# A change to a kernel

A Trainium2 kernel in Tile for eight cores. Each change is traced through the code before it is run; then its result is given, and at the end why.

## The inputs

From the reference program:

~~~python
kernel_name = 'mk_hybrid_d1_jaxref_r4_0f58e4'
~~~

The reference program's inputs, by name, type and shape, before any split over the cores:

~~~text
L0_attn_a_x: bfloat16 [32, 512, 256]
L0_attn_a_ln1_g: bfloat16 [256]
L0_attn_a_ln1_b: bfloat16 [256]
L0_attn_a_w_qkv: bfloat16 [256, 768]
L0_attn_a_b_qkv: bfloat16 [768]
L0_attn_a_w_out: bfloat16 [256, 256]
L0_attn_a_b_out: bfloat16 [256]
L0_attn_a_ln2_g: bfloat16 [256]
L0_attn_a_ln2_b: bfloat16 [256]
L0_attn_a_w1: bfloat16 [256, 1024]
L0_attn_a_b1: bfloat16 [1024]
L0_attn_a_w2: bfloat16 [1024, 256]
L0_attn_a_b2: bfloat16 [256]
L0_attn_b_Wq: bfloat16 [256, 256]
L0_attn_b_bq: bfloat16 [256]
L0_attn_b_Wk: bfloat16 [256, 256]
L0_attn_b_bk: bfloat16 [256]
L0_attn_b_Wv: bfloat16 [256, 256]
L0_attn_b_bv: bfloat16 [256]
L0_attn_b_Wo: bfloat16 [256, 256]
L0_attn_b_bo: bfloat16 [256]
L0_ffn_expert_embeddings: bfloat16 [8, 256]
L0_ffn_first_linear: bfloat16 [8, 512, 256]
L0_ffn_second_linear: bfloat16 [8, 256, 512]
~~~

## The kernel

This version passes the check below. Parts that the changes do not touch are left out, as marked.

~~~python
import numpy as np
import ml_dtypes
from concourse import mybir
import concourse.bass as bass
from concourse.libnrt import CoreAddress, get_dma_mask_from_physical, logical_to_physical_core_id
BF = mybir.dt.bfloat16
F32 = mybir.dt.float32
U32 = mybir.dt.uint32
I32 = mybir.dt.int32
ACT = mybir.ActivationFunctionType
ALU = mybir.AluOpType
AX = mybir.AxisListType
EPS = 1e-5
G8 = [list(range(8))]
CAP = 2048.0
def input_shard_spec():
    return {}
def _consts():
    bf = ml_dtypes.bfloat16
    i = np.arange(128)
    ident = np.eye(128, dtype=np.float32).astype(bf)
    tri = (i[:, None] <= i[None, :]).astype(np.float32).astype(bf)
# ... lines 23 to 50 left out
    def g(r, k):
        return 8 * k + (r if k % 2 == 0 else 7 - r)
# ... lines 53 to 60 left out
    return dict(ident=ident, tri=tri, cmask=cmask, alibi=alibi, gm=gm,
                small=np.concatenate([hma, hmb, qcb, blk], 1))
def bc(ap, n, axis):
    v = ap.unsqueeze(axis)
    shp = list(v.shape)
    shp[axis] = n
    return v.broadcast_to(shp)
def kernel(tc, ins, outs):
    nc = tc.nc
    out = outs[0]
    I = {k[3:]: v[tuple(slice(None) for _ in v.shape)] for k, v in ins.items()}
    C = _consts()
    D = {k: nc.inline_tensor(v, "cst_" + k) for k, v in C.items()}
    pid = nc.partition_id()
    from contextlib import ExitStack
    es = ExitStack()
    with es:
# ... lines 78 to 87 left out
        def mmt(shape, dt=F32):
            return pmm.tile(shape, dt, name="mm", tag="mm")
        def sct():
            return psc.tile([128, 2, 512], F32, name="sc", tag="sc")
        def act_(shape, dt=F32):
            return pmm.tile(shape, dt, name="ac", tag="mm")
        def pot(shape, dt=F32):
            return ppo.tile(shape, dt, name="po", tag="po")
        xin = t1.tile([128, 16, 256], BF, name="xin", tag="xin")
        engs = [nc.sync, nc.scalar]
        def xload(k):
            off = (pid + 8 * k) if k % 2 == 0 else (8 * k + 7 - pid)
            nc.sync.dma_start(out=xin[:, 4 * k:4 * k + 4, :],
                              in_=I["attn_a_x"][bass.ds(off, 1), :, :].rearrange("a (t p) c -> p (a t) c", p=128))
        def load(name, shape, src, eng=nc.sync, dt=BF):
            t = wp.tile(shape, dt, name=name)
            eng.dma_start(out=t[:], in_=src)
            return t
        xload(0)
        ident = load("ident", [128, 128], D["ident"][:, :], eng=nc.scalar)
        colsb = wp.tile([128, 32], BF, name="colsb")
        nc.vector.memset(colsb[:], 0.0)
        ncol = [0]
        def colload(src, n, eng=nc.scalar):
            c0 = ncol[0]
            ncol[0] += n
            eng.dma_start(out=colsb[:, c0:c0 + n], in_=src.rearrange("(k p) -> p k", p=128))
            return c0
        cols = wp.tile([128, 32], F32, name="cols")
# ... lines 117 to 139 left out
        hmq = wp.tile([128, 8, 64], BF, name="hmq")
        nc.vector.tensor_copy(hmq[:], bc(small[:, 0:8], 64, 2))
        hmb, qcb = small[:, 8:12], small[:, 12:13]
        blk = wp.tile([128, 4], BF, name="blk")
        nc.vector.tensor_copy(blk[:], small[:, 13:17])
        gfl = wp.tile([128, 8], F32, name="gfl")
        nc.vector.memset(gfl[:], 0.0)
        gfi = wp.tile([128, 14], I32, name="gfi")
        bva = wp.tile([128, 256], BF, name="bva")
        nc.sync.dma_start(out=bva[:], in_=bc(I["attn_a_b_qkv"][512:768], 128, 0))
        brow = wp.tile([128, 3, 256], BF, name="brow")
        nc.gpsimd.memset(brow[:], 0.0)
        nc.sync.dma_start(out=brow[0:1, 0, :], in_=bc(I["attn_a_b_out"], 1, 0))
        nc.sync.dma_start(out=brow[0:1, 1, :], in_=bc(I["attn_a_b2"], 1, 0))
        nc.sync.dma_start(out=brow[0:1, 2, :], in_=bc(I["attn_b_bo"], 1, 0))
        ones = wp.tile([128, 128], BF, name="ones")
        nc.vector.memset(ones[:], 1.0)
        wo_a = wp.tile([128, 2, 256], BF, name="wo_a")
# ... lines 158 to 164 left out
        gmt = wp.tile([128, 48], F32, name="gmt")
        nc.sync.dma_start(out=gmt[:], in_=D["gm"][bass.ds(pid, 1), :].broadcast_to([128, 48]))
        econ = wp.tile([128, 4], F32, name="econ")
        nc.vector.memset(econ[:], 2.718281828459045)
        mhalf = wp.tile([128, 4], F32, name="mhalf")
        nc.vector.memset(mhalf[:], -0.5)
        iot = wp.tile([128, 8], F32, name="iot")
        nc.gpsimd.iota(iot[:], pattern=[[1, 8]], base=0, channel_multiplier=0, allow_small_or_imprecise_dtypes=True)
        X = wp.tile([128, 16, 256], F32, name="X")
        W1T = wp.tile([128, 8, 2, 512], BF, name="W1T")
        W2T = wp.tile([128, 8, 4, 256], BF, name="W2T")
        embT = wp.tile([128, 2, 8], BF, name="embT")
        wv_b = wp.tile([128, 2, 256], BF, name="wv_b")
        wo_b = wp.tile([128, 2, 256], BF, name="wo_b")
        qadd = wp.tile([128, 4], F32, name="qadd")
        SA, SB = 352, 160
        NA, NB = 8 * SA, 8 * SB
        xs = [[nc.dram_tensor("moe_xs%d%d" % (i, j), [n, 256], BF, kind="Internal") for j, n in enumerate((NA, NB))] for i in range(2)]
        ys = [[nc.dram_tensor("moe_ys%d%d" % (i, j), [n, 256], BF, kind="Internal") for j, n in enumerate((NA, NB))] for i in range(2)]
        hs = [[nc.dram_tensor("moe_hs%d%d" % (i, j), [512, 256], BF, kind="Internal") for j in range(4)] for i in range(2)]
        def late_consts():
            pe_ = mmt([128, 2, 8], BF)
            for kc in range(2):
                nc.tensor.transpose(pe_[:, kc, :], embn[:, kc * 128:(kc + 1) * 128], ident[0:8, 0:8])
            nc.vector.tensor_copy(embT[:], pe_[:])
            zt = wp.tile([128, 256], BF, name="zt")
            nc.gpsimd.memset(zt[:], 0.0)
            for i in range(2):
                for j, n in enumerate((NA, NB)):
                    nc.sync.dma_start(out=xs[i][j].rearrange("(p j) c -> p j c", p=128), in_=bc(zt[:], n // 128, 1))
            yield
        KQ = []
        def b_consts():
            kq = t1.tile([128, 8, 512], BF, name="kq", tag="xin")
# ... lines 199 to 203 left out
            nc.sync.dma_start(out=kadd, in_=D["alibi"][:, :, :])
            nc.gpsimd.memset(kq[:, 0:4, :], 0.0)
            for i, nm in enumerate(("Wq", "Wk")):
                ws = t2.tile([128, 2, 256], BF, name="ws", tag="yt")
                nc.sync.dma_start(out=ws[:], in_=I["attn_b_" + nm].rearrange("(k p) n -> p k n", p=128))
                for kc in range(2):
                    nc.gpsimd.tensor_copy(wqk[:, i, kc, :, 0:16], ws[:, kc, :].rearrange("p (h d) -> p h d", d=16))
                yield
            for g in range(4):
                nc.gpsimd.tensor_scalar(kadd[:, g, :], kadd[:, g, :], cols[:, c_bk + g:c_bk + g + 1], None, op0=ALU.add)
                yield
            nc.vector.tensor_scalar(qadd[:], cols[:, c_bq:c_bq + 4], qcb, None, op0=ALU.add)
# ... lines 216 to 219 left out
            bvr = wp.tile([128, 256], BF, name="bvr")
            nc.gpsimd.memset(bvr[:], 0.0)
            blo = wp.tile([1, 256], BF, name="blo")
            nc.vector.tensor_copy(bvr[0:1, :], pb[:])
# ... lines 224 to 228 left out
        def prep_expert(e):
            s1 = t2.tile([128, 4, 256], BF, name="s1", tag="xg")
            nc.sync.dma_start(out=s1[:], in_=I["ffn_first_linear"][e].rearrange("(c p) h -> p c h", p=128))
            s2 = t2.tile([128, 2, 512], BF, name="s2", tag="yt")
# ... lines 233 to 245 left out
        def weave(main, n_main, *chains, lead=0):
            for _ in range(lead):
                next(main, None)
            n_main -= lead
            state = [[sum(n for _, n in c), 0, (x for gen, _ in c for x in gen)] for c in chains]
            for i, _ in enumerate(main):
                for st in state:
                    want = st[0] * (i + 1) // n_main
                    while st[1] < want:
                        if next(st[2], "end") == "end":
                            st[1] = st[0]
                            break
                        st[1] += 1
            alive = [st[2] for st in state]
            while alive:
                alive = [c for c in alive if next(c, "end") != "end"]
        def weave3(*a):
            weave(*a, lead=2)
        def run(*gens):
            for gen in gens:
                for _ in gen:
                    pass
        def stats(src4, tag):
            st = t2.tile([128, 4, 6], F32, name="st" + tag)
            mv = mo4.tile([128, 4, 2], F32, name="mv" + tag)
            for t in range(4):
                nc.vector.bn_stats(st[:, t, :], src4[:, t, :])
                nc.vector.bn_aggr(mv[:, t, :], st[:, t, :])
            return mv
        def rsq(var, tag):
            a = t2.tile([128, 4], F32, name="rs_" + tag)
            r = mo4.tile([128, 4], F32, name="rr_" + tag)
            q = t2.tile([128, 4], F32, name="rq_" + tag)
            nc.vector.tensor_scalar(a[:], var, EPS, None, op0=ALU.add)
            nc.vector.tensor_scalar(r[:].bitcast(I32), a[:].bitcast(I32), -0.5, float(0x5F3759DF), op0=ALU.mult, op1=ALU.add)
            for _ in range(2):
                nc.vector.tensor_mul(q[:], r[:], r[:])
                nc.vector.scalar_tensor_tensor(q[:], q[:], -0.5, a[:], op0=ALU.mult, op1=ALU.mult)
                nc.vector.scalar_tensor_tensor(r[:], q[:], 1.5, r[:], op0=ALU.add, op1=ALU.mult)
            return r
        def rsqp(var, tag):
            r = mo4.tile([128, 4], F32, name="rr_" + tag)
            a = t2.tile([128, 4], F32, name="rs_" + tag)
            nc.vector.tensor_scalar(a[:], var, EPS, None, op0=ALU.add)
            nc.gpsimd.tensor_tensor(r[:], a[:], mhalf[:], op=ALU.pow)
            return r
        def norm(src4, m, r, tag):
            h = t2.tile([128, 4, 256], BF, name="h" + tag)
            for t in range(4):
                nc.vector.tensor_scalar(h[:, t, :], src4[:, t, :], m[:, t:t + 1], r[:, t:t + 1],
                                        op0=ALU.subtract, op1=ALU.mult)
            return h
        def transT(src):
            pt = mmt([128, 2, 512], BF)
            for kc in range(2):
                for t in range(4):
                    nc.tensor.transpose(pt[:, kc, t * 128:(t + 1) * 128], src[:, t, kc * 128:(kc + 1) * 128], ident[:])
            return pt
        def scaled_T(h, gcol, bcol, tag):
            hT = t2.tile([128, 2, 512], BF, name=tag)
            pt = transT(h)
            nc.vector.tensor_scalar(hT[:, 0, :], pt[:, 0, :], cols[:, gcol:gcol + 1], cols[:, bcol:bcol + 1],
                                    op0=ALU.mult, op1=ALU.add)
            nc.scalar.activation(hT[:, 1, :], pt[:, 1, :], ACT.Identity, bias=cols[:, bcol + 1:bcol + 2],
                                 scale=cols[:, gcol + 1:gcol + 2])
            return hT
# ... lines 312 to 315 left out
        def qb_part(s, u):
            QB = t4.tile([128, 2, 2, 8, 64], BF, name="QB", tag="QB")
            for g in range(2):
                q4 = s.qt[:, g, u * 128:u * 128 + 128].rearrange("p (b q) -> p b q", q=64)
                (nc.gpsimd if g else nc.vector).tensor_tensor(QB[:, g], bc(q4, 8, 2), hmq[:].unsqueeze(1).broadcast_to([128, 2, 8, 64]), op=ALU.mult)
            s.QB.append(QB)
        def pre1(k, x=None):
# ... lines 323 to 326 left out
            v2 = t2.tile([128, 4], F32, name="v2")
# ... lines 328 to 330 left out
            s.rr = mo4.tile([128, 4], F32, name="rr")
            nc.vector.tensor_mul(s.rr[:], r1[:], r2[:])
            s.nmr = mo4.tile([128, 4], F32, name="nmr")
            nc.vector.scalar_tensor_tensor(s.nmr[:], mv[:, :, 0], -1.0, r1[:], op0=ALU.mult, op1=ALU.mult)
            yield
        def front1(k):
# ... lines 337 to 341 left out
            s.KT = KT = t2.tile([128, 2, 576], BF, name="KT")
            nc.gpsimd.memset(KT[:, :, 0:64], 0.0)
            s.qt = t2.tile([128, 2, 512], BF, name="qt1")
            s.QB = []
            yield
            s.VA = VA = t2.tile([128, 4, 8, 33], BF, name="VA")
            s.VS = VS = t2.tile([128, 4, 8, 33], BF, name="VS")
            nc.gpsimd.memset(VA[:, :, :, 16], 1.0)
            nc.gpsimd.memset(VS[0:64, 0], 0.0)
            nc.gpsimd.memset(VS[0:64, 0, :, 16], 1.0)
            for t in range(0, 4, 2):
                pv = act_([128, 2, 256])
# ... lines 354 to 357 left out
                bv4 = bva[:].rearrange("p (h r d) -> p r h d", r=2, d=16)
                nc.vector.tensor_tensor(VA[:, t:t + 2, :, 0:16], pv4[:, :, 0], bc(bv4[:, 0], 2, 1), op=ALU.add)
                nc.vector.tensor_tensor(VA[:, t:t + 2, :, 17:33], pv4[:, :, 1], bc(bv4[:, 1], 2, 1), op=ALU.add)
                yield
            nc.sync.dma_start(out=VS[64:128, :], in_=VA[0:64, :])
# ... lines 363 to 379 left out
        def guard1():
            wg = t1.tile([128, 2, 512], BF, name="wg", tag="x2")
            for kc in range(2):
                nc.scalar.activation(wg[:, kc, :], wqkv[:, kc, 0:512], ACT.Identity, scale=cols[:, c_g1 + kc:c_g1 + kc + 1])
            bd = t1.tile([128, 8, 16], BF, name="bd", tag="xn")
            nc.gpsimd.tensor_copy(bd[:], bc(small[:, 0:8], 16, 2))
            bdm = bd[:].rearrange("p h d -> p (h d)")
            pg = act_([128, 4, 128])
# ... lines 388 to 392 left out
            gm_ = t1.tile([128, 4, 128], F32, name="gm_", tag="lo")
            nc.vector.tensor_tensor(gm_[:], pg[:], bc(bdm, 4, 1), op=ALU.mult)
            ra = t2.tile([128, 4], F32, name="ra")
            nc.vector.tensor_reduce(ra[:], gm_[:], axis=AX.X, op=ALU.add, apply_absolute_value=True)
# ... lines 397 to 400 left out
            bb = t2.tile([128, 4], F32, name="bb")
            nc.vector.tensor_tensor(bb[:], pb[:], cols[:, c_qk:c_qk + 4], op=ALU.add)
            b2 = t2.tile([128, 4], BF, name="b2")
# ... lines 404 to 409 left out
            rm = t2.tile([128, 1], BF, name="rm")
# ... lines 411 to 413 left out
            r1 = t2.tile([1, 1], BF, name="r1m")
# ... lines 415 to 418 left out
            s1 = wp.tile([128, 1], F32, name="sc1")
# ... lines 420 to 423 left out
        def cmaskT():
            pt = mmt([64, 128], BF)
            nc.tensor.transpose(pt[:], cmask[:, 0:64], ident[:])
            mT = t2.tile([64, 128], BF, name="mT")
            nc.vector.tensor_copy(mT[:], pt[:])
            return mT
        def safe1(s, b, QB, Pt, mT):
            for g in range(2):
                S = sct()[0:64, :, :].rearrange("p j (h c) -> p (j h) c", c=128)
                for h in range(8):
                    nc.tensor.matmul(S[:, h, :], QB[:, g, b % 2, h, :], s.KT[:, g, b * 64:b * 64 + 128], start=True, stop=True)
                Z = t1.tile([128, 8, 128], F32, name="Z", tag="xn")
                nc.vector.tensor_tensor(Z[0:64], S, bc(mT[:], 8, 1), op=ALU.add)
                m = t2.tile([128, 8], F32, name="m1s")
                nc.vector.tensor_reduce(m[0:64, :], Z[0:64], axis=AX.X, op=ALU.max)
                nc.vector.tensor_tensor(Z[0:64], Z[0:64], bc(m[0:64, :], 128, 2), op=ALU.subtract)
                E = t1.tile([128, 8, 128], BF, name="E1", tag="x2")
                nc.scalar.activation(E[0:64], Z[0:64], ACT.Exp)
# ... lines 442 to 445 left out
        def main1(k, safe=False):
            s = L1[k]
            s.R = R = t2.tile([128, 8, 8, 16], BF, name="Ra")
            mT = cmaskT() if safe else None
            for b in range(8):
                if b in (0, 2):
                    qb_part(s, 2 + b // 2)
                QB = s.QB[b // 2]
                Pt = t2.tile([128, 2, 512], BF, name="Pt", tag="P")
                if safe:
                    safe1(s, b, QB, Pt, mT)
                else:
                    S = sct()
# ... lines 459 to 464 left out
                V = s.VS[:, b // 2] if b % 2 == 0 else s.VA[:, b // 2]
                for hp in range(8):
                    nc.tensor.matmul(po[:, hp, :], Pt[:, hp // 4, (hp % 4) * 128:(hp % 4) * 128 + 128], V[:, hp, :], start=True, stop=True)
                rc = t2.tile([128, 8], F32, name="rca")
                nc.vector.reciprocal(rc[:], po[:, :, 16])
                nc.vector.tensor_tensor(R[0:64, b], po[0:64, :, 0:16], bc(rc[0:64], 16, 2), op=ALU.mult)
                nc.vector.tensor_tensor(R[64:128, b], po[64:128, :, 17:33], bc(rc[64:128], 16, 2), op=ALU.mult)
                yield
        def back1(k):
# ... lines 474 to 479 left out
            OT = t2.tile([128, 2, 512], BF, name="OT")
# ... lines 481 to 483 left out
            x2 = t1.tile([128, 4, 256], F32, name="x2", tag="x2")
# ... lines 485 to 501 left out
            G = [t3.tile([128, 4, 512], BF, name="G", tag="G") for _ in range(2)]
# ... lines 503 to 520 left out
        def front3(k, safe=False):
# ... lines 522 to 527 left out
            hT = t2.tile([128, 2, 512], BF, name="hT")
# ... lines 529 to 532 left out
            s.QK = QK = [t4.tile([128, 4, 512], BF, name="QK", tag="QB") for _ in range(2)]
            s.Vb = Vb = t2.tile([128, 4, 16, 17], BF, name="Vb", tag="VA")
            nc.gpsimd.memset(Vb[:, :, :, 16], 1.0)
            wqk, kadd = KQ
            if not safe:
                s.nm = None
                s.sq = t1.tile([128, 2, 4, 512], BF, name="sq", tag="x2")
            def qk(g):
                pq = mmt([128, 512])
                for kc in range(2):
                    nc.tensor.matmul(pq[:], wqk[:, 0, kc, 4 * g:4 * g + 4, :].rearrange("p h d -> p (h d)"), hT[:, kc, :], start=kc == 0, stop=kc == 1)
                nc.vector.tensor_scalar(QK[0][:, g, :], pq[:], qadd[:, g:g + 1], None, op0=ALU.add)
                pk = mmt([128, 512])
                for kc in range(2):
                    nc.tensor.matmul(pk[:], wqk[:, 1, kc, 4 * g:4 * g + 4, :].rearrange("p h d -> p (h d)"), hT[:, kc, :], start=kc == 0, stop=kc == 1)
                nc.vector.tensor_tensor(QK[1][:, g, :], pk[:], kadd[:, g, :], op=ALU.add)
                if not safe:
                    for i in range(2):
                        nc.vector.tensor_tensor(s.sq[:, i, g, :], QK[i][:, g, :], QK[i][:, g, :], op=ALU.mult)
# ... lines 552 to 568 left out
        def guard3(s, g0, g1):
            if s.nm is None:
                s.nm = t2.tile([128, 16], F32, name="nm")
            n = 4 * (g1 - g0)
            nr = t2.tile([128, 2, 16], BF, name="nr")
# ... lines 574 to 583 left out
            nx = t2.tile([16, 2], F32, name="nx")
            nc.vector.tensor_reduce(nx[0:n, :], pt[:], axis=AX.X, op=ALU.max)
            pw = t2.tile([16, 2], F32, name="pw")
            nc.vector.tensor_mul(pw[0:n, 0:1], nx[0:n, 0:1], nx[0:n, 1:2])
            nc.vector.tensor_scalar(pw[0:n, 1:2].bitcast(I32), pw[0:n, 0:1].bitcast(I32), 0.5, float(0x1FBD1DF5), op0=ALU.mult, op1=ALU.add)
            dg = t2.tile([16, 16], BF, name="dg")
# ... lines 590 to 595 left out
        def mask3(s, g):
            QM = t3.tile([128, 4, 512], BF, name="QM", tag="G")
            for a in range(4):
                nc.vector.tensor_scalar(QM[:, a, :], s.QK[0][:, g, :], hmb[:, a:a + 1], None, op0=ALU.mult)
            s.QM.append(QM)
        def safe3(s, g, a, QM, Pt):
            for q in range(4):
                S = mmt([128, 512])
                nc.tensor.matmul(S[:], QM[:, a, q * 128:(q + 1) * 128], s.QK[1][:, g, :], start=True, stop=True)
                m = t2.tile([128, 1], F32, name="m3s")
                nc.vector.tensor_reduce(m[:], S[:], axis=AX.X, op=ALU.max)
                nc.vector.tensor_scalar(m[:], m[:], -1.0, None, op0=ALU.mult)
                E = t1.tile([128, 512], BF, name="E3", tag="x2")
# ... lines 609 to 613 left out
        def main3(k, safe=False):
            s = L3[k]
            s.Ob = Ob = t2.tile([128, 4, 256], BF, name="Ob", tag="VS")
            s.QM = []
            rs = t2.tile([128, 4, 4, 4], F32, name="rs")
            mask3(s, 0)
            for g in range(4):
                po = pot([128, 4, 4, 17])
                for a in range(4):
                    if a == 2 and g < 3:
                        mask3(s, g + 1)
                    QM = s.QM[g]
                    Pt = t2.tile([128, 4, 512], BF, name="Pb", tag="P")
                    if safe:
                        safe3(s, g, a, QM, Pt)
                    for c in range(0 if safe else 2):
                        S = sct()
# ... lines 631 to 638 left out
                rc = t2.tile([128, 4, 4], F32, name="rcb")
# ... lines 640 to 644 left out
            if not safe:
                lo = t2.tile([128, 1], F32, name="rlo")
                nc.vector.tensor_reduce(lo[:], rs[:].rearrange("p g q a -> p (g q a)"), axis=AX.X, op=ALU.min)
                nc.vector.tensor_scalar(gfl[:, k:k + 1], lo[:], 1e-25, None, op0=ALU.is_lt)
        def back3(k):
            s = L3[k]
            X4 = X[:, 4 * k:4 * k + 4, :]
            pt = transT(s.Ob)
            OT = t2.tile([128, 2, 512], BF, name="OT")
            nc.vector.tensor_copy(OT[:], pt[:])
            yield
            bvr = B3[0]
            for t0 in range(0, 4, 2):
                pj = act_([128, 2, 256])
                for u in range(2):
                    t = t0 + u
                    for kc in range(2):
                        nc.tensor.matmul(pj[:, u], OT[:, kc, t * 128:(t + 1) * 128], wo_b[:, kc, :], start=kc == 0, stop=False)
                    nc.tensor.matmul(pj[:, u], ones[:], bvr[:], start=False, stop=True)
                nc.vector.tensor_tensor(X4[:, t0:t0 + 2, :], pj[:], X4[:, t0:t0 + 2, :], op=ALU.add)
                yield
# ... lines 666 to 668 left out
        def moe_begin(mi, plain=False):
            M = Moe()
            M.plain = plain
            M.mi = mi
            M.cnt = (t1 if plain else mo).tile([128, 4, 8], F32, name="cntp" if plain else "cnt")
            M.wk, M.cum, M.idx, M.oh, M.lpos, M.send = ([None] * 4 for _ in range(6))
            M.wsp = [None] * 4
            M.sc = [[], []]
            M.flb = mo.tile([128, 4], BF, name="flb")
            M.fli = mo.tile([128, 6], I32, name="fli")
            return M
        def route(M, k):
# ... lines 681 to 685 left out
            h = t2.tile([128, 4, 256], BF, name="hm")
            xn = t1.tile([128, 4, 256], F32, name="xn", tag="xn")
            lo = t1.tile([128, 4, 256], BF, name="lo")
# ... lines 689 to 694 left out
            hT = t1.tile([128, 2, 512], BF, name="hTm")
            loT = t1.tile([128, 2, 512], BF, name="loT")
# ... lines 697 to 706 left out
            lg = t2.tile([128, 4, 8], F32, name="lg")
            nc.vector.tensor_copy(lg[:], pl[:])
            yield
            m8 = t2.tile([128, 4, 8], F32, name="m8")
            ix = t2.tile([128, 4, 8], U32, name="ix")
# ... lines 712 to 714 left out
            ixf = t2.tile([128, 4, 2], F32, name="ixf")
            nc.vector.tensor_copy(ixf[:], ix[:, :, 0:2])
            dd = t2.tile([128, 4], F32, name="dd")
            nc.vector.tensor_sub(dd[:], m8[:, :, 1], m8[:, :, 0])
            ee = t2.tile([128, 4], F32, name="ee")
            nc.gpsimd.tensor_tensor(ee[:], econ[:], dd[:], op=ALU.pow)
            oh = mo4.tile([128, 2, 4, 8], F32, name="oh")
# ... lines 722 to 725 left out
            dn = t2.tile([128, 4], F32, name="dn")
            nc.vector.tensor_scalar(dn[:], ee[:], 1.0, None, op0=ALU.add)
            pr = t2.tile([128, 4, 2], F32, name="pr")
            nc.vector.reciprocal(pr[:, :, 0], dn[:])
            nc.vector.tensor_mul(pr[:, :, 1], pr[:, :, 0], ee[:])
            onp = t2.tile([128, 4, 2], F32, name="onp")
            nc.vector.tensor_scalar(onp[:], pr[:], 0.0, None, op0=ALU.is_gt)
            wk = mo4.tile([128, 4, 8], F32, name="wkp" if M.plain else "wk")
            tmp = t2.tile([128, 4, 8], F32, name="tmpw")
# ... lines 735 to 737 left out
            on = t2.tile([128, 4, 8], BF, name="on")
# ... lines 739 to 747 left out
            cum = mo4.tile([128, 4, 8], F32, name="cum")
# ... lines 749 to 755 left out
        def slots(M, k, h, cum, oh, ixf, onp):
            S = SA if k < 2 else SB
            j = 0 if k < 2 else 1
            lc = mo4.tile([128, 4, 8], F32, name="lc")
            if k == 1:
                nc.vector.tensor_tensor(lc[:], cum[:], bc(M.cnt[:, 0, :], 4, 1), op=ALU.add)
            else:
                nc.vector.tensor_copy(lc[:], cum[:])
            M.lpos[k] = lc
            pp = t2.tile([128, 2, 4, 8], F32, name="pp")
            nc.vector.tensor_tensor(pp[:], oh[:], bc(lc[:], 2, 1), op=ALU.mult)
            ps_ = t2.tile([128, 2, 4], F32, name="ps_")
            nc.vector.tensor_reduce(ps_[:], pp[:], axis=AX.X, op=ALU.add)
            inb = mo4.tile([128, 2, 4], F32, name="inb")
            nc.vector.tensor_scalar(inb[:], ps_[:], float(S), None, op0=ALU.is_le)
            nc.vector.tensor_tensor(inb[:], inb[:], onp[:].rearrange("p t s -> p s t"), op=ALU.mult)
            fi = t2.tile([128, 2, 4], F32, name="fi")
            nc.vector.scalar_tensor_tensor(fi[:], ixf[:].rearrange("p t s -> p s t"), float(S), ps_[:], op0=ALU.mult, op1=ALU.add)
            fs = t2.tile([128, 2, 4], F32, name="fs")
            nc.vector.tensor_scalar(fs[:], inb[:], -100000.0, 99999.0, op0=ALU.mult, op1=ALU.add)
            nc.vector.tensor_add(fs[:], fs[:], fi[:])
            si = t2.tile([128, 2, 4], U32, name="si")
# ... lines 778 to 780 left out
            gi = mo4.tile([128, 2, 4], U32, name="gi")
            nc.vector.tensor_copy(gi[:], fi[:])
            M.idx[k] = (gi, inb)
            M.send[k] = (S, j, si, h)
            yield
        def scatter(M, k):
            S, j, si, h = M.send[k]
            for t in range(4):
                for s in range(2):
                    d = nc.gpsimd.indirect_dma_start(xs[M.mi][j][:, :], bass.IndirectOffsetOnAxis(ap=si[:, s, t:t + 1], axis=0),
                                                     h[:, t, :], None, bounds_check=8 * S - 1, oob_is_err=False)
                    for p in M.sc[j]:
                        tc.declare_no_dep(d.ins, p.ins, reason="each slot row is written by one token only")
                    M.sc[j].append(d)
                    yield
        N_S = 8
        N_R = 10
        def gather_counts(M, src, n, name):
            ev = mo.tile([128, 8, n], F32, name=name)
            with tc.collective(replica_groups=G8, shared_outs=[ev[:]], sems=1) as cc:
                (recv,) = cc.sems
                inc = cc.remote_dma_broadcast_einops(ev[:], src, remote_sem=recv, repeat="R p f -> S p R f")
                cc.wait_inc(recv, inc, acquire=[ev[:]])
            return ev
        def live(M, k, ofs):
            cum, wk = M.cum[k], M.wk[k]
            nc.vector.tensor_tensor(cum[:], cum[:], bc(ofs, 4, 1), op=ALU.add)
            nc.vector.tensor_scalar(cum[:], cum[:], CAP, None, op0=ALU.is_le)
            nc.vector.tensor_tensor(wk[:], wk[:], cum[:], op=ALU.mult)
            if k < 3 and not M.plain:
                pp = t2.tile([128, 2, 4, 8], F32, name="pp")
                nc.vector.tensor_tensor(pp[:], M.oh[k][:], bc(wk[:], 2, 1), op=ALU.mult)
                wsp = mo4.tile([128, 2, 4], F32, name="wsp")
                nc.vector.tensor_reduce(wsp[:], pp[:], axis=AX.X, op=ALU.add)
# ... lines 815 to 817 left out
                fl = t2.tile([128, 1], F32, name="fl")
                nc.vector.tensor_reduce(fl[:], wk[:].rearrange("p t e -> p (t e)"), axis=AX.X, op=ALU.max)
                nc.vector.tensor_scalar(M.flb[:, k:k + 1], fl[:], 0.0, None, op0=ALU.is_gt)
        def flags(M):
            if M.plain or M.mi:
                return
            pf = act_([128, 4])
            nc.tensor.matmul(pf[:], ones[:], M.flb[:], start=True, stop=True)
            nc.vector.tensor_copy(M.fli[:, 0:4], pf[:])
            with nc.allow_low_precision(reason="integer counts"):
                nc.vector.tensor_reduce(M.fli[:, 4:5], pf[:], axis=AX.X, op=ALU.add)
        def exchange01(M):
            M.ev = ev = gather_counts(M, M.cnt[:, 0:2, :].rearrange("p k e -> p (k e)"), 16, "ev01")
            yield
            evv = ev[:].rearrange("p r (k e) -> p e (r k)", e=8)
            for k in range(2):
                of8 = t2.tile([128, 8, 16], F32, name="of8")
                nc.vector.tensor_tensor(of8[:], evv, bc(gmt[:, 16 * k:16 * k + 16], 8, 1), op=ALU.mult)
                ofs = t2.tile([128, 8], F32, name="ofs")
                nc.vector.tensor_reduce(ofs[:], of8[:], axis=AX.X, op=ALU.add)
                live(M, k, ofs[:])
                yield
            M.tot = (t1 if M.plain else mo).tile([128, 8], F32, name="totp" if M.plain else "tot")
            nc.vector.tensor_reduce(M.tot[:], evv, axis=AX.X, op=ALU.add)
            yield
        def exchange2(M):
            ev = gather_counts(M, M.cnt[:, 2, :], 8, "ev2")
            yield
            evv = ev[:].rearrange("p r e -> p e r")
            of8 = t2.tile([128, 8, 8], F32, name="of8")
            nc.vector.tensor_tensor(of8[:], evv, bc(gmt[:, 32:40], 8, 1), op=ALU.mult)
            ofs = t2.tile([128, 8], F32, name="ofs")
            nc.vector.tensor_reduce(ofs[:], of8[:], axis=AX.X, op=ALU.add)
            nc.vector.tensor_add(ofs[:], ofs[:], M.tot[:])
            live(M, 2, ofs[:])
            s2 = t2.tile([128, 8], F32, name="s2t")
            nc.vector.tensor_reduce(s2[:], evv, axis=AX.X, op=ALU.add)
            nc.vector.tensor_add(M.tot[:], M.tot[:], s2[:])
            al = t2.tile([128, 1], F32, name="al")
            nc.vector.tensor_reduce(al[:], M.tot[:], axis=AX.X, op=ALU.min)
            nc.vector.tensor_scalar(M.flb[:, 3:4], al[:], CAP, None, op0=ALU.is_lt)
            flags(M)
            yield
        N_X1, N_X2 = 4, 2
        class Expert:
            def __init__(self, M, j, e, busy):
                self.M, self.j, self.e, self.busy = M, j, e, busy
                self.S = (SA, SB)[j]
                self.nt, self.rem = self.S // 128, self.S % 128
                self.r0 = e * self.S
            def load(self):
                S, nt, rem, r0, src = self.S, self.nt, self.rem, self.r0, xs[self.M.mi][self.j]
                xg = t2.tile([128, 3, 256], BF, name="xg", tag="xg")
                nc.sync.dma_start(out=xg[:, 0:nt, :], in_=src[r0:r0 + nt * 128, :].rearrange("(j p) c -> p j c", p=128))
                nc.sync.dma_start(out=xg[0:rem, nt, :], in_=src[r0 + nt * 128:r0 + S, :])
                pt = mmt([128, 2, S], BF)
                for t in range(nt + 1):
                    n = 128 if t < nt else rem
                    for kc in range(2):
                        nc.tensor.transpose(pt[:, kc, t * 128:t * 128 + n], xg[0:n, t, kc * 128:(kc + 1) * 128], ident[0:n, 0:n])
                self.xT = t2.tile([128, 2, S], BF, name="xT", tag="xT")
                nc.vector.tensor_copy(self.xT[:], pt[:])
            def up(self, ic):
                if ic == 0:
                    self.HT = t2.tile([128, 4, self.S], BF, name="HTs", tag="HT")
                ph = mmt([128, self.S])
                for kc in range(2):
                    nc.tensor.matmul(ph[:], W1T[:, self.e, kc, ic * 128:(ic + 1) * 128], self.xT[:, kc, :], start=kc == 0, stop=kc == 1)
                if ic % 2 or self.busy:
                    nc.vector.tensor_scalar(self.HT[:, ic, :], ph[:], 0.0, None, op0=ALU.max)
                else:
                    nc.scalar.activation(self.HT[:, ic, :], ph[:], ACT.Relu)
            def down(self, t):
                nt, rem, r0, dst = self.nt, self.rem, self.r0, ys[self.M.mi][self.j]
                if t == 0:
                    self.yt = t2.tile([128, 3, 256], BF, name="yt", tag="yt")
# ... lines 894 to 901 left out
                if t == nt:
                    eng = nc.scalar if self.e == 7 else nc.sync
                    eng.dma_start(out=dst[r0:r0 + nt * 128, :].rearrange("(j p) c -> p j c", p=128), in_=self.yt[:, 0:nt, :])
                    eng.dma_start(out=dst[r0 + nt * 128:r0 + self.S, :], in_=self.yt[0:rem, nt, :])
        N_E = 5
        def experts(M, j, es_, busy=False):
            E = [Expert(M, j, e, busy) for e in es_]
            nd = E[0].nt + 1
            for i in range(len(E) + 2):
                if i < len(E):
                    E[i].load()
                    yield
                for q in range(4):
                    if 0 <= i - 1 < len(E):
                        E[i - 1].up(q)
                    if 0 <= i - 2 < len(E) and q < nd:
                        E[i - 2].down(q)
                    if 0 <= i - 1 < len(E):
                        yield
        def dense(M, k):
            X4 = X[:, 4 * k:4 * k + 4, :]
            h = t2.tile([128, 4, 256], BF, name="hm")
            nc.sync.dma_start(out=h[:], in_=hs[M.mi][k].rearrange("(t p) c -> p t c", p=128))
            hT = t1.tile([128, 2, 512], BF, name="hTm")
            pt = transT(h)
            nc.vector.tensor_copy(hT[:], pt[:])
            with tc.For_i(0, 8) as e:
                HT = t3.tile([128, 4, 512], BF, name="HTr", tag="G")
# ... lines 930 to 934 left out
                for t in range(4):
# ... lines 936 to 938 left out
                    wcol = t2.tile([128, 1], F32, name="wcol")
                    nc.vector.tensor_copy(wcol[:], M.wk[k][:, t, bass.ds(e, 1)])
                    nc.vector.scalar_tensor_tensor(X4[:, t, :], py[:], wcol[:], X4[:, t, :], op0=ALU.mult, op1=ALU.add)
        def flag(M, c):
            return nc.values_load(M.fli[0:1, c:c + 1], min_val=0, max_val=512, skip_runtime_bounds_check_because="sum of at most four counts of at most 128")
        def gflag(c):
            return nc.values_load(gfi[0:1, c:c + 1], min_val=0, max_val=2048, skip_runtime_bounds_check_because="sum of twelve counts of at most 128")
        def last_live(M):
            ev = gather_counts(M, M.cnt[:, 3, :], 8, "ev2")
            of8 = t2.tile([128, 8, 8], F32, name="of8")
            nc.vector.tensor_tensor(of8[:], ev[:].rearrange("p r e -> p e r"), bc(gmt[:, 40:48], 8, 1), op=ALU.mult)
            ofs = t2.tile([128, 8], F32, name="ofs")
            nc.vector.tensor_reduce(ofs[:], of8[:], axis=AX.X, op=ALU.add)
            nc.vector.tensor_add(ofs[:], ofs[:], M.tot[:])
            live(M, 3, ofs[:])
        def alive3(M):
            run(route(M, 3))
            last_live(M)
            dense(M, 3)
        def rare(M):
            with tc.If(flag(M, 4) > 0):
                for k in range(3):
                    with tc.If(flag(M, k) > 0):
                        dense(M, k)
                with tc.If(flag(M, 3) > 0):
                    alive3(M)
        def exchange_guard(M, ev, cc, sem):
            nc.vector.tensor_copy(gfl[:, 5:8], M.flb[:, 0:3])
            n = cc.remote_dma_broadcast_einops(ev[:], gfl[:], remote_sem=sem, repeat="R p f -> S p R f")
            cc.wait_inc(sem, n, acquire=[ev[:]])
            yield
            gs = t2.tile([128, 8], F32, name="gs")
            nc.vector.tensor_reduce(gs[:], ev[:].rearrange("p r f -> p f r"), axis=AX.X, op=ALU.add)
            gb = t2.tile([128, 12], BF, name="gb")
            nc.vector.tensor_scalar(gb[:, 0:8], gs[:], 0.0, None, op0=ALU.is_gt)
            nc.vector.tensor_copy(gb[:, 8:12], M.flb[:])
            pf = act_([128, 12])
            nc.tensor.matmul(pf[:], ones[:], gb[:], start=True, stop=True)
            nc.vector.tensor_copy(gfi[:, 0:12], pf[:])
            with nc.allow_low_precision(reason="integer counts"):
                nc.vector.tensor_reduce(gfi[:, 12:13], pf[:, 0:5], axis=AX.X, op=ALU.add)
                nc.vector.tensor_reduce(gfi[:, 13:14], pf[:], axis=AX.X, op=ALU.add)
            yield
        def redo():
            for k in range(4):
                xk = t2.tile([128, 4, 256], BF, name="xk", tag="xg")
                off = (pid + 8 * k) if k % 2 == 0 else (8 * k + 7 - pid)
                nc.sync.dma_start(out=xk[:], in_=I["attn_a_x"][bass.ds(off, 1), :, :].rearrange("a (t p) c -> p (a t) c", p=128))
                run(pre1(k, xk[:]), front1(k), main1(k, True), back1(k))
            for mi in range(2):
                M = moe_begin(mi, True)
# ... lines 990 to 998 left out
        def outputs():
            with tc.collective(replica_groups=G8, shared_outs=[yd[k][hf][:, :, :] for k in range(4) for hf in range(2)], sems=8) as cc:
                for k in range(4):
                    send(k, cc, cc.sems[2 * k:2 * k + 2])
                    recv(k, cc)
        def last_stage(M):
            with tc.If(gflag(13) > 0):
                run(*[prep_expert(e) for e in range(8)])
                for k in range(3):
                    with tc.If(gflag(8 + k) > 0):
                        dense(M, k)
                with tc.If(gflag(11) > 0):
                    alive3(M)
                outputs()
                with tc.If(gflag(12) > 0):
                    redo()
        def combine(M, k):
            gi = M.idx[k][0]
            j = 0 if k < 2 else 1
            for t in range(4):
                for s in range(2):
                    yg = mo4.tile([128, 256], BF, name="yg")
                    nc.gpsimd.indirect_dma_start(yg[:], None, ys[M.mi][j][:, :], bass.IndirectOffsetOnAxis(ap=gi[:, s, t:t + 1], axis=0))
                    nc.vector.scalar_tensor_tensor(X[:, 4 * k + t, :], yg[:], M.wsp[k][:, s, t:t + 1], X[:, 4 * k + t, :], op0=ALU.mult, op1=ALU.add)
                    yield
        N_C = 8
        yd = [[nc.dram_tensor("y_all%d%d" % (k, hf), [8, 128, 512], BF, kind="Internal") for hf in range(2)] for k in range(4)]
        inc = {}
        def send(k, cc, sems, dst=None):
            for hf in range(2):
                yo = t2.tile([128, 512], BF, name="yo")
                nc.vector.tensor_copy(yo[:], X[:, 4 * k + 2 * hf:4 * k + 2 * hf + 2, :].rearrange("p t c -> p (t c)"))
                if dst is None:
                    n = cc.remote_dma_broadcast_einops(yd[k][hf][:, :, :], yo[:], remote_sem=sems[hf], repeat="R p f -> S R p f")
                else:
                    n = cc.remote_dma_broadcast_einops(dst[hf], yo[:], remote_sem=sems[hf], repeat="R p f -> S p R f")
                inc[k, hf] = sems[hf], n
        def send_first(cc, sems, ks, dsts):
            yo = [[t4.tile([128, 512], BF, name="yp", tag="QB") for _ in range(2)] for _ in ks]
            for i, k in enumerate(ks):
                for hf in range(2):
                    nc.vector.tensor_copy(yo[i][hf][:], X[:, 4 * k + 2 * hf:4 * k + 2 * hf + 2, :].rearrange("p t c -> p (t c)"))
            for arm in tc.SwitchCoreId([mybir.EngineType.Pool], n=128):
                r = arm.logical % 8
                phys = [logical_to_physical_core_id(arm.logical - r + c, arm.node_id_4) for c in range(8)]
                to = CoreAddress.from_physical(phys[0])
                masks = [get_dma_mask_from_physical(p, phys[0]) for p in phys]
                for i in range(len(ks)):
                    for hf in range(2):
                        cc.remote_dma(dsts[i][hf][:, r, :], yo[i][hf][:], remote_sem=sems[2 * i + hf], pid=to.pnc,
                                      routing_id=to.rid, dma_engine_mask=masks[r])
                if r == 0:
                    for i in range(len(ks)):
                        for hf in range(2):
                            cc.wait_inc(sems[2 * i + hf], sum(bin(m).count("1") for m in masks), acquire=[dsts[i][hf]])
        def recv(k, cc, dst=None, queues=(nc.sync, nc.scalar)):
            run(recv_(k, cc, dst, queues))
        def recv_(k, cc, dst, queues):
            for hf in range(2):
                if (k, hf) in inc:
                    cc.wait_inc(*inc.pop((k, hf)), acquire=[yd[k][hf][:, :, :] if dst is None else dst[hf]])
                for r in range(8):
                    g = 8 * k + (r if k % 2 == 0 else 7 - r)
                    queues[r % len(queues)].dma_start(out=out[g, 256 * hf:256 * hf + 256, :].rearrange("(t p) c -> p t c", p=128),
                                                      in_=(yd[k][hf][r] if dst is None else dst[hf][:, r, :]).rearrange("p (t c) -> p t c", c=256))
                    if r % 2:
                        yield
        def sendg(k, cc, sems, dst=None):
            send(k, cc, sems, dst)
            yield
        def recvg(k, cc, dst=None):
            yield from recv_(k, cc, dst, (nc.sync,))
        N_V = 8
        def idle(n):
            for _ in range(n):
                yield
        def take(gen, n):
            for _ in range(n):
                if next(gen, "end") == "end":
                    return
                yield
        M = moe_begin(0)
        M2 = moe_begin(1)
        run(pre1(0))
        weave(front1(0), N_F1, [(guard1(), 3), (idle(3), 3)])
        weave(main1(0), 8, [(pre1(1), 1), (front1(1), N_F1)], [(pre1(2), 1), (pre1(3), 1), (late_consts(), 1)] + [(prep_expert(e), 2) for e in range(4)])
        weave(main1(1), 8, [(back1(0), N_B1)], [(front1(2), N_F1)], [(prep_expert(e), 2) for e in range(4, 8)])
# ... lines 1086 to 1090 left out
        eb = experts(M, 1, range(8))
        weave(take(eb, 26), 26, [(combine(M, 0), N_C)])
        rare(M)
        weave(front3(0), N_F3 + 2, [(eb, 14)])
        weave3(main3(0), 16, [(combine(M, 1), N_C), (front3(1), N_F3), (idle(3), 3)])
        weave3(main3(1), 16, [(back3(0), N_B3), (route(M2, 0), N_R), (scatter(M2, 0), N_S)], [(combine(M, 2), N_C), (front3(2), N_F3), (idle(3), 3)])
        weave3(main3(2), 16, [(back3(1), N_B3), (route(M2, 1), N_R), (scatter(M2, 1), N_S)], [(front3(3), N_F3), (idle(3), 3)])
        last = main3(3)
        weave(experts(M2, 0, range(8)), 8 * N_E, [(back3(2), N_B3), (route(M2, 2), N_R), (scatter(M2, 2), N_S), (exchange01(M2), N_X1), (exchange2(M2), N_X2)], [(take(last, 2), 2)])
        evg = wp.tile([128, 8, 8], F32, name="evg")
        y0 = [t1.tile([128, 8, 512], BF, name="ya", tag=g)[:] for g in ("x2", "xn")]
        y1 = [yd[1][hf][:, :, :] for hf in range(2)]
        y2, y3 = ([W[:, 4 * hf:4 * hf + 4].rearrange("p e k c -> p (e k c)").rearrange("p (r f) -> p r f", f=512) for hf in range(2)] for W in (W2T, W1T))
        with tc.collective(replica_groups=G8, shared_outs=y0 + y1 + [evg[:]], sems=5) as cc:
            weave(experts(M2, 1, range(8)), 8 * N_E, [(take(last, 9), 9)],
                  [(combine(M2, 0), N_C), (sendg(0, cc, cc.sems[0:2], y0), 1), (combine(M2, 1), N_C), (sendg(1, cc, cc.sems[2:4]), 1), (recvg(0, cc, y0), N_V), (idle(8), 8)])
            guard = exchange_guard(M2, evg, cc, cc.sems[4])
            run(take(last, 20), take(guard, 1), back3(3), combine(M2, 2), recvg(1, cc))
        with tc.collective(replica_groups=G8, shared_outs=y2 + y3, sems=4) as cc:
            send_first(cc, cc.sems[0:4], (3, 2), (y3, y2))
            recv(3, cc, y3)
            recv(2, cc, y2)
            run(guard)
        last_stage(M2)
~~~

## The check

Each version is built for the chip and then run in the instruction-level simulator with its race detector on. The run must end, and the outputs must be finite and agree with the reference within bounds. A version can fail by a data race, a semaphore race, a deadlock, NaN or inf, wrong values, a read of memory that it has not written, or a refusal by the build. The simulator fills memory that was never written with NaN and refuses most reads of bytes that still belong to an earlier tile. Tile gives a tile its slot at its first write; tiles of one tag take their slots in the order in which the code first writes them, while other ready work may be reordered; a deadlock over slots is found when the kernel is built.

## Change 1, to the kernel above

~~~diff
--- before.py
+++ after.py
@@ -181,6 +181,7 @@
         NA, NB = 8 * SA, 8 * SB
         xs = [[nc.dram_tensor("moe_xs%d%d" % (i, j), [n, 256], BF, kind="Internal") for j, n in enumerate((NA, NB))] for i in range(2)]
         ys = [[nc.dram_tensor("moe_ys%d%d" % (i, j), [n, 256], BF, kind="Internal") for j, n in enumerate((NA, NB))] for i in range(2)]
+        yd = [[nc.dram_tensor("y_all%d%d" % (k, hf), [8, 128, 512], BF, kind="Internal") for hf in range(2)] for k in range(4)]
         hs = [[nc.dram_tensor("moe_hs%d%d" % (i, j), [512, 256], BF, kind="Internal") for j in range(4)] for i in range(2)]
         def late_consts():
             pe_ = mmt([128, 2, 8], BF)
@@ -189,6 +190,9 @@
             nc.vector.tensor_copy(embT[:], pe_[:])
             zt = wp.tile([128, 256], BF, name="zt")
             nc.gpsimd.memset(zt[:], 0.0)
+            for hf in range(2):
+                for x in range(2):
+                    nc.sync.dma_start(out=yd[1][hf][:, :, 256 * x:256 * x + 256].rearrange("r p c -> p r c"), in_=bc(zt[:], 8, 1))
             for i in range(2):
                 for j, n in enumerate((NA, NB)):
                     nc.sync.dma_start(out=xs[i][j].rearrange("(p j) c -> p j c", p=128), in_=bc(zt[:], n // 128, 1))
@@ -1022,7 +1026,6 @@
                     nc.vector.scalar_tensor_tensor(X[:, 4 * k + t, :], yg[:], M.wsp[k][:, s, t:t + 1], X[:, 4 * k + t, :], op0=ALU.mult, op1=ALU.add)
                     yield
         N_C = 8
-        yd = [[nc.dram_tensor("y_all%d%d" % (k, hf), [8, 128, 512], BF, kind="Internal") for hf in range(2)] for k in range(4)]
         inc = {}
         def send(k, cc, sems, dst=None):
             for hf in range(2):
@@ -1045,7 +1048,7 @@
                 masks = [get_dma_mask_from_physical(p, phys[0]) for p in phys]
                 for i in range(len(ks)):
                     for hf in range(2):
-                        cc.remote_dma(dsts[i][hf][:, r, :], yo[i][hf][:], remote_sem=sems[2 * i + hf], pid=to.pnc,
+                        cc.remote_dma(dsts[i][hf][:, r, :] if len(dsts[i][hf].shape) == 3 and dsts[i][hf].shape[0] == 128 else dsts[i][hf][r], yo[i][hf][:], remote_sem=sems[2 * i + hf], pid=to.pnc,
                                       routing_id=to.rid, dma_engine_mask=masks[r])
                 if r == 0:
                     for i in range(len(ks)):
@@ -1063,8 +1066,8 @@
                                                       in_=(yd[k][hf][r] if dst is None else dst[hf][:, r, :]).rearrange("p (t c) -> p t c", c=256))
                     if r % 2:
                         yield
-        def sendg(k, cc, sems, dst=None):
-            send(k, cc, sems, dst)
+        def sendg(k, cc, sems, dst):
+            send_first(cc, sems, (k,), (dst,))
             yield
         def recvg(k, cc, dst=None):
             yield from recv_(k, cc, dst, (nc.sync,))
@@ -1099,11 +1102,12 @@
         weave(experts(M2, 0, range(8)), 8 * N_E, [(back3(2), N_B3), (route(M2, 2), N_R), (scatter(M2, 2), N_S), (exchange01(M2), N_X1), (exchange2(M2), N_X2)], [(take(last, 2), 2)])
         evg = wp.tile([128, 8, 8], F32, name="evg")
         y0 = [t1.tile([128, 8, 512], BF, name="ya", tag=g)[:] for g in ("x2", "xn")]
+        nc.gpsimd.memset(y0[1], 0.0)
         y1 = [yd[1][hf][:, :, :] for hf in range(2)]
         y2, y3 = ([W[:, 4 * hf:4 * hf + 4].rearrange("p e k c -> p (e k c)").rearrange("p (r f) -> p r f", f=512) for hf in range(2)] for W in (W2T, W1T))
         with tc.collective(replica_groups=G8, shared_outs=y0 + y1 + [evg[:]], sems=5) as cc:
             weave(experts(M2, 1, range(8)), 8 * N_E, [(take(last, 9), 9)],
-                  [(combine(M2, 0), N_C), (sendg(0, cc, cc.sems[0:2], y0), 1), (combine(M2, 1), N_C), (sendg(1, cc, cc.sems[2:4]), 1), (recvg(0, cc, y0), N_V), (idle(8), 8)])
+                  [(combine(M2, 0), N_C), (sendg(0, cc, cc.sems[0:2], y0), 1), (combine(M2, 1), N_C), (sendg(1, cc, cc.sems[2:4], y1), 1), (recvg(0, cc, y0), N_V), (idle(8), 8)])
             guard = exchange_guard(M2, evg, cc, cc.sems[4])
             run(take(last, 20), take(guard, 1), back3(3), combine(M2, 2), recvg(1, cc))
         with tc.collective(replica_groups=G8, shared_outs=y2 + y3, sems=4) as cc:
~~~

### Trace

1. Hunks in order.
   - `yd` (4×2 DRAM tensors, [8,128,512]) is declared earlier and its old declaration is removed.
   - `late_consts` adds four sync DMAs of zeros from `zt` into `yd[1][hf]`.
   - `send_first` selects `dsts[i][hf][:, r, :]` or `dsts[i][hf][r]` by shape.
   - `sendg` calls `send_first` instead of `send`, so it takes two `yp` tiles of tag QB per call.
   - Pool `memset(y0[1], 0.0)` is added (t1, tag xn).
   - `sendg(1)` gets `y1`.

2. Is every new use of `yd` after its declaration? It now stands beside `xs`, before `late_consts`, `send` and `recv_`. The name and shapes are unchanged.

3. Zero DMAs: the destination slice [8,128,256] rearranged is [128,8,256], and `bc(zt[:], 8, 1)` is [128,8,256]. Two column halves times two `hf` cover all of `yd[1]`. The memset of `zt` precedes them. Partition is dim 0 of the SBUF source, and a source may repeat, as the Trainium skill's DMA page states. Local reads of `yd[1]` on any core thus find zeros or sent data.

4. Shape test: `y0` is [128,8,512], giving `[:, r, :]` = [128,512]. `y1` is [8,128,512], its first size is 8, giving `[r]` = [128,512]. `y2` and `y3` have 128 first. All match `yo`.

5. Semaphores: `sems[0:2]` serve k=0, `sems[2:4]` k=1, `cc.sems[4]` the guard. Inside each call `sems[2 * i + hf]` has i=0, so indices 0 and 1. Core 0 waits for `sum(bin(m).count("1") for m in masks)`, the contributions of eight senders. Each semaphore has one destination. `inc` gets no entry for k=0 or 1, so `recv_` skips its wait; core 0's wait stands in the arm with `acquire=[dsts[i][hf]]`. No second increment meets a wait.

6. Tag QB slots: by the name t4, four are taken; the pool line is omitted. `front3(2)` and `front3(3)` each take two `QK`. `yp` for k=0 takes the two of stage 2, whose `main3(2)` is finished. `yp` for k=1 needs two more: those of stage 3, or those of the k=0 `yp` tiles once their sends are done. Its chain holds 8+1+8+1+8+8=34 items against 40 steps; item 18 falls at step 22, when `take(last, 9)` has given 9*22//40=4 trips, six in all. `mask3(s, g + 1)` at g=2 still reads `s.QK[0]` later.

7. Is that a deadlock? The `yp` copies for k=1 may wait for later reads of QK. Those reads need QM (tag G), P, sc and po, none of which waits on `yp`. Other ready work may be reordered, so there is no printed cycle. A cycle would need the switch on `mybir.EngineType.Pool` to stop scheduling on the other engines; the printed lines do not show that. This remains a risk, not a finding.

8. Who writes `y0` now? Formerly the broadcast wrote all eight rows on every core. Now `to = CoreAddress.from_physical(phys[0])` sends only to core 0. On cores 1 to 7, `recvg(0, cc, y0)` still runs `in_=(... dst[hf][:, r, :])` for both halves, r=0 to 7.

9. `y0[1]`: the Pool memset covers all 8192 bytes per partition before the collective, so tag xn is new data on every core. The memset is listed before the collective that owns `y0` as shared output, which orders remote arrivals after it. Closed.

10. `y0[0]`, tag x2: no memset. The last printed owner is `s.sq = t1.tile([128, 2, 4, 512], BF, ... tag="x2")`, 2*4*512*2=8192 bytes, the same extent as `ya`. On cores 1 to 7 no instruction writes the new tile, so the bytes are finite but still those of `sq`. The output DMA at hf=0 reads them. The stated simulator rule refuses most reads of bytes that still belong to an earlier tile. Could `acquire` close it? It sits under `if r == 0`, so cores 1 to 7 do not run that wait. Only an ownership transfer by `shared_outs` itself would, and no printed line shows one.

11. `y2` and `y3` differ: they are views of W2T and W1T, live tiles already written, so their unsent bytes on other cores are readable.

12. Weighing: the read of `y0[0]` on cores 1 to 7 happens on every schedule and is the strongest fault. The QB wait would show earlier, at build, but lacks a shown cycle. The forecast is a refused read of another tile's data, with a pass possible if entering the collective counts as a write.

Verdict before the run: it reads memory that it has not written, or goes out of bounds (chance of passing: 37 in 100).

### Result

The version read memory that it had not written, or went out of bounds.

~~~text
concourse.bass_interp.WorkerFailure: Worker process crashed during simulation: 2 (exit code 1), 4 (exit code 1), 7 (exit code 1), 8 (exit code 1)
Worker 2 raised RuntimeError: Attempt to read data for sbuf tensor ya_7106 (id: 829) accessed memory that's potentially conflicting with
- sq_5873 (line 543, id: 694)
~~~

## Trying a fix

Step 10 found this fault: `ya_7106` is `y0[0]`, `sq_5873` the `s.sq` tile of tag x2 at line 543, and workers 2, 4, 7 and 8 crashed on that read. The added memset covers only `y0[1]`; `y0[0]` needs the same local first write.

~~~diff
--- before.py
+++ after.py
@@ -1103,4 +1103,5 @@
         evg = wp.tile([128, 8, 8], F32, name="evg")
         y0 = [t1.tile([128, 8, 512], BF, name="ya", tag=g)[:] for g in ("x2", "xn")]
+        nc.gpsimd.memset(y0[0], 0.0)
         nc.gpsimd.memset(y0[1], 0.0)
         y1 = [yd[1][hf][:, :, :] for hf in range(2)]
~~~

The new memset gives `y0[0]` its slot on every core and writes all 8192 bytes per partition before the collective, so cores 1 to 7 read zeros. It needs no added space and must wait for the last use of `sq`, which comes earlier in the code. `yd[1]` is already zeroed. The build already accepted the QB slots. A race between the sends and the later collectives could have been hidden, but the same pattern already serves `y2` and `y3`. Chance of passing: 85 in 100.

The patched version passed the check.

The try's "workers 2, 4, 7 and 8 crashed on that read" says more than the message: it shows the refused read for worker 2, and for 4, 7 and 8 only the exit code. The run confirms that a local first write of `y0[0]` removes the refusal; the patched version was not run on a chip. The patch cures the unwritten read, and the rows on cores 1 to 7 now hold zeros, not results. On core 0 the sent rows overwrite the zeros, so the memset changes no result there; it only gives the other cores defined bytes to read. It gives up no part of the change, but the memset must wait for `sq`; that its last use comes earlier rests on left-out lines. Storing `y0` only on core 0 would be another place to mend.

## Why change 1 failed

The check's rule decides: most reads of bytes that still belong to an earlier tile are refused, this output DMA's among them, whatever finite values they hold. Before the change, `remote_dma_broadcast_einops` in `send` filled all eight rows of both `y0` halves on every core, and `cc.wait_inc` with these buffers in `acquire` put the output reads after those writes.

On a chip those cores would likely store stale finite bytes in rows that carry no result, as the passing kernel already does for k = 2 and 3. That reading comes from the code and is not run; core 0 receives all eight rows.

The trace in hindsight. The forecast was right, and step 10 decided it.

False in step 10: "cores 1 to 7 do not run that wait". `cc.wait_inc` executes nothing on any core by default, and the join pads the other arms to the largest count, so reads after it wait for that count. A count writes no bytes, so the conclusion stands. Step 5's "Core 0 waits" is false likewise: later accesses of the `acquire` buffers wait.

The sums in steps 6 and 10 recount: 34 items, step 22, 4 trips, 8192 bytes. Step 6 took four QB slots from the name `t4`, a guess. The QB deadlock doubt is settled: the build finished, and the patched version passes with the same `yp` tiles. Step 11's readability is borne out too.

To carry over. When a broadcast is replaced by a send to one core, list every receive buffer that all cores still read and find a local writer for each on the cores that no longer receive, or drop the read there. Clearing one of two sibling tiles leaves the other uncleared, here still owned by its tag's previous tile.
